# Start-up reordering of the conv and FFN kernel: A row sums moved to ScalarE, broadcast sums moved to the z banks, B transposes spread into the first body, steady-state splits reordered

A Trainium2 kernel in raw Bass, reviewed for correctness before it was run.

## The reference

~~~python
import numpy as np
import jax
import jax.numpy as jnp
def _softmax(x, axis=-1):
    return jax.nn.softmax(x, axis=axis)
def _gelu(x):
    return jax.nn.gelu(x, approximate=True)
def _silu(x):
    return jax.nn.silu(x)
def _sigmoid(x):
    return jax.nn.sigmoid(x)
def _layernorm(x, axis=-1, eps=1e-05):
    m = jnp.mean(x, axis=axis, keepdims=True)
    v = jnp.var(x, axis=axis, keepdims=True)
    return (x - m) / jnp.sqrt(v + eps)
def _scatter_add(tgt, idx, src, axis=0):
    return tgt.at[idx].add(src)
def _segment_sum(src, seg, n):
    return jax.ops.segment_sum(src, seg, n)
kernel_name = 'mk_adaln_ffn_d1_seqx_r4_bf0c65'
def setup_inputs(seed: int=0):
    np.random.seed(seed)
    _w = jnp.asarray
    def _rec_inputs():
        import jax
        import jax.numpy as jnp
        _rk = jax.random.key(seed)
        x = -0.000125 + 0.9999 * jax.random.normal(jax.random.fold_in(_rk, 1), (32, 64, 1024), jnp.float32)
        _lenS = 64 - jax.random.randint(jax.random.fold_in(_rk, 7), (32,), 0, max(1, 64 // 4) + 1, jnp.int32)
        _lenS2 = 64 - jax.random.randint(jax.random.fold_in(_rk, 8), (32,), 0, max(1, 64 // 4) + 1, jnp.int32)
        cond_128 = 0.0061147 + 1.02565 * jax.random.normal(jax.random.fold_in(_rk, 11), (32, 128), jnp.float32)
        fside_S_0 = -0.022604 + 0.987366 * jax.random.normal(jax.random.fold_in(_rk, 12), (64,), jnp.float32)
        return (x, cond_128, fside_S_0)
    x, cond_128, fside_S_0 = _rec_inputs()
    def _L0_cond_setup():
        import jax, jax.numpy as jnp
        import numpy as np
        from jax import lax
        N, C_IN, L = (32, 64, 1024)
        C_OUT, K, GROUPS = (64, 9, 4)
        C_DIM, PAD, STRIDE = (128, 4, 1)
        key = jax.random.key(seed)
        k1, k2, k3, k4, k5 = jax.random.split(key, 5)
        x = jax.random.normal(k1, (N, C_IN, L), dtype=jnp.float32)
        c = jax.random.normal(k2, (N, C_DIM), dtype=jnp.float32)
        weight = jax.random.normal(k3, (C_OUT, C_IN // GROUPS, K), dtype=jnp.float32)
        c_weight = jax.random.normal(k4, (C_OUT, C_DIM), dtype=jnp.float32)
        bias = jax.random.normal(k5, (C_OUT,), dtype=jnp.float32)
        return {'x': x, 'c': c, 'weight': weight, 'c_weight': c_weight, 'bias': bias}
    _L0_cond_all = _L0_cond_setup()
    _L0_cond_in = {k: v for k, v in _L0_cond_all.items() if k in ('weight', 'c_weight')}
    del _L0_cond_all
    def _L0_ffn_setup():
        import jax, jax.numpy as jnp
        import numpy as np
        IN_F = 1024
        OUT_F = 1024
        RANK = 8
        NUM_EXPERTS = 64
        TOP_K = 16
        ROUTER_DIM = 16
        ALPHA = 32
        SCALING = ALPHA / TOP_K
        BOTTLENECK = NUM_EXPERTS * RANK
        key = jax.random.key(seed)
        ks = jax.random.split(key, 5)
        x = jax.random.normal(ks[0], (4, 1024, IN_F), dtype=jnp.float32)
        bound_a = float(np.sqrt(6.0 / IN_F))
        A_w = jax.random.uniform(ks[1], (BOTTLENECK, IN_F), jnp.float32, -bound_a, bound_a)
        B_w = jax.random.normal(ks[2], (OUT_F, BOTTLENECK), dtype=jnp.float32) * 0.02
        Wq_w = jax.random.normal(ks[3], (ROUTER_DIM, IN_F), dtype=jnp.float32) * 0.02
        keys = jax.random.normal(ks[4], (NUM_EXPERTS, ROUTER_DIM), dtype=jnp.float32) * 0.01
        return {'x': x, 'A_w': A_w, 'B_w': B_w, 'Wq_w': Wq_w, 'keys': keys}
    _L0_ffn_all = _L0_ffn_setup()
    _L0_ffn_in = {k: v for k, v in _L0_ffn_all.items() if k in ('A_w', 'B_w', 'Wq_w', 'keys')}
    del _L0_ffn_all
    return {'x': x, 'cond_128': cond_128, 'fside_S_0': fside_S_0, 'L0_cond_weight': _L0_cond_in['weight'], 'L0_cond_c_weight': _L0_cond_in['c_weight'], 'L0_ffn_A_w': _L0_ffn_in['A_w'], 'L0_ffn_B_w': _L0_ffn_in['B_w'], 'L0_ffn_Wq_w': _L0_ffn_in['Wq_w'], 'L0_ffn_keys': _L0_ffn_in['keys']}
def reference(x, cond_128, fside_S_0, L0_cond_weight, L0_cond_c_weight, L0_ffn_A_w, L0_ffn_B_w, L0_ffn_Wq_w, L0_ffn_keys):
    import jax
    import jax.numpy as jnp
    def _L0_cond_ref(x, c, weight, c_weight, bias):
        import jax, jax.numpy as jnp
        import numpy as np
        from jax import lax
        N, C_IN, L = (32, 64, 1024)
        C_OUT, K, GROUPS = (64, 9, 4)
        C_DIM, PAD, STRIDE = (128, 4, 1)
        out = lax.conv_general_dilated(x, weight, window_strides=(STRIDE,), padding=[(PAD, PAD)], dimension_numbers=('NCH', 'OIH', 'NCH'), feature_group_count=GROUPS)
        ctx = jnp.einsum('nd,od->no', c, c_weight)
        out = out + ctx[:, :, None] + bias[None, :, None]
        return out
    def _L0_ffn_ref(x, A_w, B_w, Wq_w, keys):
        import jax, jax.numpy as jnp
        import numpy as np
        IN_F = 1024
        OUT_F = 1024
        RANK = 8
        NUM_EXPERTS = 64
        TOP_K = 16
        ROUTER_DIM = 16
        ALPHA = 32
        SCALING = ALPHA / TOP_K
        BOTTLENECK = NUM_EXPERTS * RANK
        q = jnp.einsum('bsd,rd->bsr', x, Wq_w)
        scores = jnp.einsum('bsr,er->bse', q, keys)
        top_vals, top_idx = jax.lax.top_k(scores, TOP_K)
        top_w = jax.nn.softmax(top_vals, axis=-1)
        gate = jnp.sum(jax.nn.one_hot(top_idx, NUM_EXPERTS, dtype=top_w.dtype) * top_w[..., None], axis=-2)
        z = jnp.einsum('bsd,nd->bsn', x, A_w)
        z = z.reshape(*z.shape[:-1], NUM_EXPERTS, RANK)
        z_gated = (z * gate[..., None]).reshape(*z.shape[:-2], BOTTLENECK)
        out = jnp.einsum('bsn,on->bso', z_gated, B_w) * SCALING
        return out
    x = x + _L0_ffn_ref(_L0_cond_ref(x, cond_128, L0_cond_weight, L0_cond_c_weight, fside_S_0), L0_ffn_A_w, L0_ffn_B_w, L0_ffn_Wq_w, L0_ffn_keys)
    return x
_drawn_inputs = setup_inputs
def setup_inputs(seed=0):
    import zlib
    import numpy as np
    out = dict(_drawn_inputs(seed))
    spreads = {}
    factors = {}
    for name, (base, spread) in spreads.items():
        noise = np.random.default_rng([zlib.crc32(name.encode()), seed]).standard_normal(out[name].shape)
        drawn = base * np.exp(spread * noise) if base else spread * noise
        out[name] = jnp.asarray(drawn.astype(out[name].dtype))
    for name, factor in factors.items():
        out[name] = (out[name] * factor).astype(out[name].dtype)
    return out
~~~

## The kernel before

This version passed the check below.

~~~python
from contextlib import ExitStack
import concourse.bass as bass
from concourse import mybir
ALU = mybir.AluOpType
ACT = mybir.ActivationFunctionType
F32 = mybir.dt.float32
F32R = mybir.dt.float32r
P = 128
TAKEN = -float(2**127)
SCALING = 2.0
def adaln_ffn(nc, x, cond, bias, conv_w, cond_w, A_w, B_w, Wq_w, keys, out):
    N, C, L = x.shape
    CO, CI, K = conv_w.shape
    G = C // CI
    PAD = K // 2
    R = 8
    NB = L // R
    NM = NB + 1
    LP = R * NM
    NT = N * C // P
    NN = P // C
    NG = NN * G
    J = A_w.shape[0]
    E, RD = keys.shape
    RANK = J // E
    JC = J // P
    JQ = J + RD
    HB = JQ // 2
    OC = L // P
    D = cond.shape[1]
    assert CI * R == P and NB == P and D == P and K <= R + 1 and C == 64 and NN == 2
    assert 2 * HB == JQ and HB <= 512 and HB % RANK == 0 and NT == 16
    x_v = x.rearrange("(i n) c l -> i (n c) l", n=NN)
    out_v = out.rearrange("(i n) c l -> i (n c) l", n=NN)
    with ExitStack() as ctx:
        def sb(name, shape, dt=F32):
            return ctx.enter_context(nc.sbuf_tensor(name, shape, dt))
        def ps(name, shape):
            return ctx.enter_context(nc.psum_tensor(name, shape, F32))
        def sem(name):
            return ctx.enter_context(nc.semaphore(name))
        ident = sb("ident", [P, P])
        ones = sb("ones", [P, P])
        x_all = sb("x_all", [P, NT, LP])
        x_cut = sb("x_cut", [P, R, NM])
        x_blk = sb("x_blk", [P, NG, NM])
        x_hi = sb("x_hi", [P, NG, NM], F32R)
        x_lo = sb("x_lo", [P, NG, NM], F32R)
        w_pad = sb("w_pad", [CO, CI, 3 * R])
        w_cut = sb("w_cut", [CO, 2, R, P])
        w_hi = sb("w_hi", [P, 2, G, R * CI], F32R)
        w_lo = sb("w_lo", [P, 2, G, R * CI], F32R)
        h_sb = sb("h_sb", [P, G, NN, NB])
        h_hi = sb("h_hi", [P, R, P], F32R)
        h_lo = sb("h_lo", [P, R, P], F32R)
        a_hi = sb("a_hi", [P, R, JQ], F32R)
        a_lo = sb("a_lo", [P, R, JQ], F32R)
        b_hi = sb("b_hi", [P, JC, L], F32R)
        b_lo = sb("b_lo", [P, JC, L], F32R)
        wq_nat = sb("wq_nat", [RD, L])
        keys_nat = sb("keys_nat", [E, RD])
        keys_t = sb("keys_t", [RD, E])
        cw_nat = sb("cw_nat", [P, D])
        cw_t = sb("cw_t", [D, P])
        c_nat = sb("c_nat", [N, D])
        c_t = sb("c_t", [D, N])
        bias2 = sb("bias2", [P, 1])
        u = sb("u", [P, NT])
        row_sum = sb("row_sum", [P, JC + 1])
        diag = sb("diag", [P, JQ])
        sum_bc = sb("sum_bc", [P, JQ])
        z_s = sb("z_s", [P, J])
        z_g = sb("z_g", [P, J])
        zt_hi = sb("zt_hi", [P, JC, P], F32R)
        zt_lo = sb("zt_lo", [P, JC, P], F32R)
        q_s = sb("q_s", [P, RD])
        q_t = sb("q_t", [RD, P])
        sc = sb("sc", [P, E])
        sc_a = sb("sc_a", [P, E])
        sc_b = sb("sc_b", [P, E])
        top_a = sb("top_a", [P, 8])
        top_b = sb("top_b", [P, 8])
        neg_max = sb("neg_max", [P, 1])
        e_all = sb("e_all", [P, E])
        e_top = sb("e_top", [P, E])
        e_sum = sb("e_sum", [P, 1])
        e_inv = sb("e_inv", [P, 1])
        o_sb = sb("o_sb", [P, L])
        A_AT, B_AT = NT - 2 * JC, NT - JC
        a_nat = x_all[:, A_AT:A_AT + JC, PAD:PAD + L]
        b_nat = x_all[:, B_AT:NT, PAD:PAD + L]
        p_conv = ps("p_conv", [P, 2, 512])
        p_z = ps("p_z", [P, 2, 512])
        p_out = ps("p_out", [P, 2, 512])
        p_t = ps("p_t", [P, 512])
        p_h = ps("p_h", [P, 512])
        QT, SC = slice(HB, HB + P), slice(HB + P, HB + P + E)
        CWT, CT, KT, U, WQT = (slice(a, a + n) for a, n in ((0, P), (128, N), (160, E), (224, N), (256, R * RD)))
        def a_bank(r):
            return (p_out[:, 0, :], p_out[:, 1, :], p_t[:])[r % 3]
        def tokens(h, n):
            return h[:, :, n * C:(n + 1) * C].rearrange("b r (g c) -> b g r c", c=CI)
        s_const = sem("s_const")
        s_iz = sem("s_iz")
        s_pads = sem("s_pads")
        s_wz = sem("s_wz")
        s_w = sem("s_w")
        s_small = [sem(f"s_small{k}") for k in range(6)]
        s_a = [sem(f"s_a{k}") for k in range(JC)]
        s_b = [sem(f"s_b{k}") for k in range(JC)]
        s_x0 = [sem(f"s_x0{k}") for k in range(4)]
        s_x = sem("s_x")
        s_cut = sem("s_cut")
        s_blk0 = [sem(f"s_blk0{g}") for g in range(G)]
        s_blk = sem("s_blk")
        s_xhi = sem("s_xhi")
        s_xlo = sem("s_xlo")
        s_wt = sem("s_wt")
        s_wc = sem("s_wc")
        s_whi = sem("s_whi")
        s_wlo = sem("s_wlo")
        s_st = sem("s_st")
        s_sc = sem("s_sc")
        s_up = sem("s_up")
        s_u = sem("s_u")
        s_at = sem("s_at")
        s_wqt = sem("s_wqt")
        s_wqhi = sem("s_wqhi")
        s_wqlo = sem("s_wqlo")
        s_ahi = sem("s_ahi")
        s_alo = sem("s_alo")
        s_rs = sem("s_rs")
        s_dg = sem("s_dg")
        s_bcp = sem("s_bcp")
        s_bc = sem("s_bc")
        s_bt = sem("s_bt")
        s_bhi = sem("s_bhi")
        s_blo = sem("s_blo")
        s_conv = sem("s_conv")
        s_hc = sem("s_hc")
        s_ht = sem("s_ht")
        s_hhi = sem("s_hhi")
        s_hlo = sem("s_hlo")
        s_zq = sem("s_zq")
        s_z = sem("s_z")
        s_zs = sem("s_zs")
        s_q = sem("s_q")
        s_qtp = sem("s_qtp")
        s_qt = sem("s_qt")
        s_scp = sem("s_scp")
        s_nm = sem("s_nm")
        s_e = sem("s_e")
        s_dve = sem("s_dve")
        s_alone = sem("s_alone")
        s_zg = sem("s_zg")
        s_ztp = sem("s_ztp")
        s_zthi = sem("s_zthi")
        s_ztlo = sem("s_ztlo")
        s_out = sem("s_out")
        s_osb = sem("s_osb")
        s_stored = sem("s_stored")
        block = ctx.enter_context(nc.Block())
        def real(t):
            return not isinstance(t, int) or 0 <= t < NT
        def after(eng, s, count):
            if not isinstance(count, int) or count > 0:
                eng.wait_ge(s, count)
        def real(t):
            return not isinstance(t, int) or 0 <= t < NT
        def after(eng, s, count):
            if not isinstance(count, int) or count > 0:
                eng.wait_ge(s, count)
        def splits(t):
            return t + G
        def w_shift(s, r):
            at = R * s - r + R
            return w_cut[:, s, r, :].rearrange("o (c p) -> o c p", p=R), w_pad[:, :, at:at + R]
        def by_phase(t):
            return x_all[:, t, :].rearrange("c (m p) -> c p m", p=R)
        def relay(eng, n, g, s):
            at = (n * G + g) * CI
            eng.dma_start(x_blk[:, g * NN + n, :], x_cut[at:at + CI]).then_inc(s, 16)
        @block.sync
        def _(sp):
            def load_x(t, s):
                sp.dma_start(x_all[:, t, PAD:PAD + L], x_v[t]).then_inc(s, 16)
            def load_a(c):
                sp.dma_start(a_nat[:, c, :], A_w[c * P:(c + 1) * P, :]).then_inc(s_a[c], 16)
            def relayout(t):
                sp.wait_ge(s_cut, t + 1)
                sp.wait_ge(s_xhi, splits(t - 1))
                sp.wait_ge(s_xlo, splits(t - 1))
                for g in range(G):
                    for n in range(NN):
                        relay(sp, n, g, s_blk)
            def body(i):
                if not isinstance(i, int):
                    sp.lower_val(splits(i + 1))
                    sp.lower_val(i + 3)
                if real(i + 2):
                    relayout(i + 2)
                if real(i + 4):
                    after(sp, s_x, 16 * i)
                    load_x(i + 4, s_x)
                if real(i - 1):
                    sp.wait_ge(s_osb, 2 * i)
                    sp.dma_start(out_v[i - 1], o_sb[:]).then_inc(s_stored, 16)
            load_x(0, s_x0[0])
            sp.wait_ge(s_wz, 1)
            sp.dma_start(w_pad[:, :, R:R + K], conv_w).then_inc(s_w, 16)
            load_a(0)
            load_a(1)
            load_a(2)
            sp.wait_ge(s_cut, 1)
            for g in range(G):
                if g == G // 2:
                    load_a(3)
                for n in range(NN):
                    relay(sp, n, g, s_blk0[g])
            load_x(1, s_x0[1])
            for k in range(JC):
                sp.dma_start(b_nat[:, k, :].rearrange("o (c j) -> o c j", c=2),
                             B_w[2 * k * P:2 * (k + 1) * P, :].rearrange("(c o) j -> o c j", c=2)).then_inc(s_b[k], 16)
                if k == 1:
                    relayout(1)
            load_x(2, s_x0[2])
            load_x(3, s_x0[3])
            body(0)
            body(1)
            sp.wait_ge(s_at, R)
            sp.wait_ge(s_bt, 2 * JC)
            sp.wait_ge(s_rs, JC)
            with sp.Fori(2, NT - 4) as i:
                body(i)
            for i in range(NT - 4, NT + 1):
                body(i)
            sp.wait_ge(s_stored, 16 * NT)
        @block.gpsimd
        def _(pool):
            nc.gpsimd.memset(ident[:], 0.0).then_inc(s_iz, 1)
            nc.gpsimd.memset(ones[:], 1.0).then_inc(s_const, 1)
            pool.wait_ge(s_iz, 1)
            nc.gpsimd.affine_select(out=ident[:], in_=ident[:], compare_op=ALU.not_equal, fill=1.0, base=0,
                                    pattern=[[-1, P]], channel_multiplier=1).then_inc(s_const, 1)
            pool.dma_start(wq_nat[:], Wq_w).then_inc(s_small[4], 16)
            for k in range(NN):
                pool.dma_start(cw_nat[k * CO:(k + 1) * CO, :], cond_w).then_inc(s_small[0], 16)
            pool.dma_start(c_nat[:], cond).then_inc(s_small[2], 16)
            pool.dma_start(keys_nat[:], keys).then_inc(s_small[3], 16)
            for k in range(NN):
                pool.dma_start(bias2[k * CO:(k + 1) * CO, :], bias.rearrange("(o a) -> o a", a=1)).then_inc(s_small[1], 16)
            pool.wait_ge(s_pads, 2)
            def cut(t):
                if isinstance(t, int):
                    pool.wait_ge(s_x0[t], 16)
                else:
                    pool.wait_ge(s_x, 16 * (t - 3))
                pool.wait_ge(s_blk, 16 * NG * (t - 1))
                nc.gpsimd.tensor_copy(x_cut[:], by_phase(t)).then_inc(s_cut, 1)
            cut(2)
            cut(3)
            with pool.Fori(4, NT) as t:
                cut(t)
        @block.scalar
        def _(act):
            def high(dst, src, s, scale=1.0):
                nc.scalar.activation(dst, src, ACT.Copy, scale=scale).then_inc(s, 1)
            def split_x(t):
                act.wait_ge(s_blk, 16 * NG * t)
                act.wait_ge(s_conv, 2 * t)
                high(x_hi[:], x_blk[:], s_xhi)
            def copy_h(t):
                for k in range(2):
                    act.wait_ge(s_conv, 2 * t + k + 1)
                    high(h_sb[:, k * G // 2:(k + 1) * G // 2], p_conv[:, k, :].rearrange("k (g n b) -> k g n b", n=NN, b=NB), s_hc)
            def split_h(t, n):
                act.wait_ge(s_ht, 2 * t + n + 1)
                high(tokens(h_hi, n), p_h[:].rearrange("b (g r c) -> b g r c", r=R, c=CI), s_hhi)
            def copy_q(i):
                act.wait_ge(s_qtp, i + 1)
                nc.scalar.activation(q_t[:], p_z[0:RD, 1, QT], ACT.Copy).then_inc(s_qt, 1)
            def exp(i):
                act.wait_ge(s_nm, i + 1)
                nc.scalar.activation(e_all[:], sc[:], ACT.Exp, bias=neg_max[:]).then_inc(s_e, 1)
            def body(i):
                if real(i - 1):
                    act.wait_ge(s_ztp, i)
                    after(act, s_out, 2 * (i - 1))
                    high(zt_hi[:], p_t[:].rearrange("j (c t) -> j c t", c=JC), s_zthi)
                if real(i):
                    copy_q(i)
                    exp(i)
                if real(i + 1):
                    copy_h(i + 1)
                if real(i + 2):
                    split_x(i + 2)
                if real(i + 1):
                    split_h(i + 1, 0)
                    split_h(i + 1, 1)
            def b_high(n):
                act.wait_ge(s_bt, n + 1)
                high(b_hi[:, n // 2, n % 2 * 512:(n % 2 + 1) * 512], p_out[:, n % 2, :], s_bhi, SCALING)
            act.wait_ge(s_w, 16)
            for r in range(R):
                dst, src = w_shift(1, r)
                high(dst, src, s_wc)
            for s in range(2):
                act.wait_ge(s_wt, s + 1)
                high(w_hi[:, s].rearrange("k g (r c) -> k r g c", c=CI),
                     p_out[:, s, :].rearrange("k (r g c) -> k r g c", g=G, c=CI), s_whi)
            act.wait_ge(s_st, 4)
            nc.scalar.activation(cw_t[:], p_t[:, CWT], ACT.Copy).then_inc(s_sc, 1)
            nc.scalar.activation(c_t[:], p_t[:, CT], ACT.Copy).then_inc(s_sc, 1)
            nc.scalar.activation(keys_t[:], p_t[0:RD, KT], ACT.Copy).then_inc(s_sc, 1)
            high(a_hi[:, :, J:JQ], p_t[:, WQT].rearrange("b (r q) -> b r q", q=RD), s_wqhi)
            for g in range(G):
                act.wait_ge(s_blk0[g], 16 * NN)
                high(x_hi[:, g * NN:(g + 1) * NN], x_blk[:, g * NN:(g + 1) * NN], s_xhi)
            copy_h(0)
            for r in range(R):
                act.wait_ge(s_at, r + 1)
                high(a_hi[:, r, 0:J], a_bank(r), s_ahi)
                if r < NN:
                    split_h(0, r)
            split_x(1)
            act.wait_ge(s_bcp, 1)
            nc.scalar.activation(sum_bc[:, 0:J], p_h[:], ACT.Copy).then_inc(s_bc, 1)
            nc.scalar.activation(sum_bc[:, J:JQ], p_t[:, 0:RD], ACT.Copy).then_inc(s_bc, 1)
            for n in range(2 * JC):
                if n == 4:
                    copy_q(0)
                if n == 6:
                    exp(0)
                b_high(n)
            copy_h(1)
            split_x(2)
            split_h(1, 0)
            split_h(1, 1)
            body(1)
            with act.Fori(2, NT - 2) as i:
                body(i)
            for i in range(NT - 2, NT + 1):
                body(i)
        @block.tensor
        def _(pe):
            def three(dst, s_hi, s_lo, m_hi, m_lo, first, last):
                nc.tensor.matmul(dst, s_hi, m_hi, start=first, stop=False)
                nc.tensor.matmul(dst, s_hi, m_lo, start=False, stop=False)
                return nc.tensor.matmul(dst, s_lo, m_hi, start=False, stop=last)
            def conv_group(g):
                k, at = g * 2 // G, g % (G // 2) * NN * NB
                for s in range(2):
                    blocks = (slice(None), slice(g * NN, (g + 1) * NN), slice(s, s + NB))
                    mm = three(p_conv[:, k, at:at + NN * NB], w_hi[:, s, g, :], w_lo[:, s, g, :],
                               x_hi[blocks], x_lo[blocks], s == 0, s == 1)
                if g % (G // 2) == G // 2 - 1:
                    mm.then_inc(s_conv, 1)
            def conv(t):
                pe.wait_ge(s_xhi, splits(t))
                pe.wait_ge(s_xlo, splits(t))
                for g in range(G):
                    conv_group(g)
            def turn_h(t, n):
                if n == 0:
                    pe.wait_ge(s_hc, 2 * (t + 1))
                else:
                    pe.wait_ge(s_hhi, 2 * t + 1)
                    pe.wait_ge(s_hlo, 2 * t + 1)
                for g in range(G):
                    mm = nc.tensor.transpose(p_h[:, g * P:(g + 1) * P], h_sb[:, g, n, :], ident[:])
                mm.then_inc(s_ht, 1)
            def z_bank(k, phases):
                for r in phases:
                    cols = slice(k * HB, (k + 1) * HB)
                    mm = three(p_z[:, k, 0:HB], h_hi[:, r, :], h_lo[:, r, :], a_hi[:, r, cols], a_lo[:, r, cols],
                               r == 0, r == R - 1)
                return mm
            def turn_q(i):
                pe.wait_ge(s_q, i + 1)
                pe.wait_ge(s_zs, 2 * i + 1)
                nc.tensor.transpose(p_z[0:RD, 1, QT], q_s[:], ident[:]).then_inc(s_qtp, 1)
            def scores(i):
                pe.wait_ge(s_qt, i + 1)
                nc.tensor.matmul(p_z[:, 1, SC], q_t[:], keys_t[:], start=True, stop=True).then_inc(s_scp, 1)
            def out_part(k, chunks):
                cols = slice(k * 512, (k + 1) * 512)
                for c in chunks:
                    mm = three(p_out[:, k, :], zt_hi[:, c, :], zt_lo[:, c, :], b_hi[:, c, cols], b_lo[:, c, cols],
                               c == 0, c == JC - 1)
                if c == JC - 1:
                    mm.then_inc(s_out, 1)
            def body(i):
                if real(i - 1):
                    pe.wait_ge(s_zg, i)
                    for c in range(JC):
                        mm = nc.tensor.transpose(p_t[:, c * P:(c + 1) * P], z_g[:, c * P:(c + 1) * P], ident[:])
                    mm.then_inc(s_ztp, 1)
                if real(i):
                    pe.wait_ge(s_hhi, 2 * (i + 1))
                    pe.wait_ge(s_hlo, 2 * (i + 1))
                    z_bank(1, range(R)).then_inc(s_zq, 1)
                    z_bank(0, range(R // 2))
                    turn_q(i)
                    z_bank(0, range(R // 2, R)).then_inc(s_z, 1)
                    scores(i)
                if real(i + 1):
                    conv(i + 1)
                if real(i - 1):
                    pe.wait_ge(s_zthi, i)
                    pe.wait_ge(s_ztlo, i)
                    after(pe, s_osb, 2 * (i - 1))
                    out_part(0, range(JC // 2))
                if real(i + 1):
                    turn_h(i + 1, 0)
                if real(i - 1):
                    out_part(0, range(JC // 2, JC))
                if real(i + 1):
                    turn_h(i + 1, 1)
                if real(i - 1):
                    out_part(1, range(JC))
            def turn_a(r):
                if r >= 3:
                    pe.wait_ge(s_ahi, r - 2)
                    pe.wait_ge(s_alo, r - 2)
                for c in range(JC):
                    if r == 0:
                        pe.wait_ge(s_a[c], 16)
                    mm = nc.tensor.transpose(a_bank(r)[:, c * P:(c + 1) * P],
                                             a_nat[:, c, :].rearrange("j (b r) -> j r b", r=R)[:, r, :], ident[:])
                mm.then_inc(s_at, 1)
            def turn_b(n):
                if n >= 2:
                    pe.wait_ge(s_bhi, n - 1)
                    pe.wait_ge(s_blo, n - 1)
                for c in range(4):
                    o = 4 * (n % 2) + c
                    if n < 2 and c % 2 == 0:
                        pe.wait_ge(s_b[o // 2], 16)
                    mm = nc.tensor.transpose(p_out[:, n % 2, c * P:(c + 1) * P],
                                             b_nat[:, o // 2, o % 2 * J + n // 2 * P:o % 2 * J + (n // 2 + 1) * P],
                                             ident[:])
                mm.then_inc(s_bt, 1)
            pe.wait_ge(s_const, 2)
            pe.wait_ge(s_wc, 2 * R)
            for s in range(2):
                for r in range(R):
                    mm = nc.tensor.transpose(p_out[:, s, r * CO:(r + 1) * CO], w_cut[:, s, r, :], ident[0:CO, 0:CO])
                mm.then_inc(s_wt, 1)
            pe.wait_ge(s_small[4], 16)
            for r in range(R):
                mm = nc.tensor.transpose(p_t[:, WQT.start + r * RD:WQT.start + (r + 1) * RD],
                                         wq_nat[:].rearrange("q (b r) -> q r b", r=R)[:, r, :], ident[0:RD, 0:RD])
            mm.then_inc(s_st, 1)
            pe.wait_ge(s_small[0], 32)
            nc.tensor.transpose(p_t[:, CWT], cw_nat[:], ident[:]).then_inc(s_st, 1)
            pe.wait_ge(s_small[2], 16)
            nc.tensor.transpose(p_t[:, CT], c_nat[:], ident[0:N, 0:N]).then_inc(s_st, 1)
            pe.wait_ge(s_small[3], 16)
            nc.tensor.transpose(p_t[0:RD, KT], keys_nat[:], ident[0:E, 0:E]).then_inc(s_st, 1)
            pe.wait_ge(s_sc, 3)
            pe.wait_ge(s_wqlo, 1)
            nc.tensor.matmul(p_t[:, U], cw_t[:], c_t[:], start=True, stop=True).then_inc(s_up, 1)
            pe.wait_ge(s_whi, 2)
            pe.wait_ge(s_wlo, 2)
            for g in range(G):
                pe.wait_ge(s_xhi, g + 1)
                pe.wait_ge(s_xlo, g + 1)
                conv_group(g)
            turn_a(0)
            turn_h(0, 0)
            turn_a(1)
            turn_h(0, 1)
            pe.wait_ge(s_u, NN)
            turn_a(2)
            pe.wait_ge(s_hhi, 2)
            pe.wait_ge(s_hlo, 2)
            for r in range(R):
                pe.wait_ge(s_ahi, r + 1)
                pe.wait_ge(s_alo, r + 1)
                z1 = z_bank(1, [r])
                z0 = z_bank(0, [r])
                if r + 3 < R:
                    turn_a(r + 3)
            z1.then_inc(s_zq, 1)
            z0.then_inc(s_z, 1)
            pe.wait_ge(s_dg, JC + 1)
            for c in range(JC):
                nc.tensor.matmul(p_h[:, c * P:(c + 1) * P], ones[:], diag[:, c * P:(c + 1) * P], start=True, stop=True)
            nc.tensor.matmul(p_t[:, 0:RD], ones[0:RD, :], diag[0:RD, J:JQ], start=True, stop=True).then_inc(s_bcp, 1)
            for n in range(2 * JC):
                if n == 4:
                    turn_q(0)
                if n == 6:
                    scores(0)
                turn_b(n)
            conv(1)
            turn_h(1, 0)
            turn_h(1, 1)
            pe.wait_ge(s_bhi, 2 * JC)
            pe.wait_ge(s_blo, 2 * JC)
            body(1)
            with pe.Fori(2, NT - 1) as i:
                body(i)
            body(NT - 1)
            body(NT)
        @block.vector
        def _(dve):
            def low(dst, src, hi, s):
                nc.vector.tensor_tensor(dst, src, hi.bitcast(F32), ALU.subtract).then_inc(s, 1)
            def cut(t):
                dve.wait_ge(s_x0[t], 16)
                nc.vector.tensor_copy(x_cut[:], by_phase(t)).then_inc(s_cut, 1)
            def split_x(t):
                dve.wait_ge(s_xhi, splits(t))
                low(x_lo[:], x_blk[:], x_hi[:], s_xlo)
            def split_h(t, n):
                dve.wait_ge(s_hhi, 2 * t + n + 1)
                low(tokens(h_lo, n), p_h[:].rearrange("b (g r c) -> b g r c", r=R, c=CI), tokens(h_hi, n), s_hlo)
            STEPS = 7
            def gate(i):
                def step(n):
                    dve.wait_ge(s_dve, STEPS * i + n)
                def step_alone(n):
                    step(n)
                    dve.sem_inc(s_alone, 1)
                dve.wait_ge(s_scp, i + 1)
                nc.vector.tensor_copy(sc[:], p_z[:, 1, SC]).then_inc(s_dve, 1)
                step_alone(1)
                nc.vector.max(top_a[:], sc[:]).then_inc(s_dve, 1)
                step(2)
                nc.vector.tensor_scalar(neg_max[:], top_a[:, 0:1], -1.0, None, ALU.mult).then_inc(s_nm, 1)
                nc.vector.match_replace(sc_a[:], top_a[:], sc[:], TAKEN).then_inc(s_dve, 1)
                step_alone(3)
                nc.vector.max(top_b[:], sc_a[:]).then_inc(s_dve, 1)
                step_alone(4)
                nc.vector.match_replace(sc_b[:], top_b[:], sc_a[:], TAKEN).then_inc(s_dve, 1)
                step(5)
                dve.wait_ge(s_e, i + 1)
                nc.vector.scalar_tensor_tensor(out=e_top[:], in0=sc_b[:], scalar=TAKEN, in1=e_all[:],
                                               op0=ALU.is_equal, op1=ALU.mult, accum_out=e_sum[:]).then_inc(s_dve, 1)
                step(6)
                nc.vector.reciprocal(e_inv[:], e_sum[:]).then_inc(s_dve, 1)
                step(7)
                dve.wait_ge(s_zs, 2 * (i + 1))
                nc.vector.scalar_tensor_tensor(
                    out=z_g[:].rearrange("t (e k) -> t e k", k=RANK),
                    in0=z_s[:].rearrange("t (e k) -> t e k", k=RANK), scalar=e_inv[:, 0:1],
                    in1=e_top[:].unsqueeze(2).to_broadcast([P, E, RANK]), op0=ALU.mult, op1=ALU.mult).then_inc(s_zg, 1)
            def add_u(i, dst, cols, src, s):
                nc.vector.scalar_tensor_tensor(out=dst, in0=sum_bc[:, cols], scalar=u[:, bass.ds(i, 1)], in1=src,
                                               op0=ALU.mult, op1=ALU.add).then_inc(s, 1)
            def z_out(i):
                dve.wait_ge(s_zq, i + 1)
                add_u(i, q_s[:], slice(J, JQ), p_z[:, 1, J - HB:HB], s_q)
                after(dve, s_zg, i)
                add_u(i, z_s[:, HB:J], slice(HB, J), p_z[:, 1, 0:J - HB], s_zs)
                dve.wait_ge(s_z, i + 1)
                add_u(i, z_s[:, 0:HB], slice(0, HB), p_z[:, 0, 0:HB], s_zs)
            def body(i):
                if real(i - 1):
                    dve.wait_ge(s_zthi, i)
                    low(zt_lo[:], p_t[:].rearrange("j (c t) -> j c t", c=JC), zt_hi[:], s_ztlo)
                if real(i):
                    z_out(i)
                    gate(i)
                if real(i + 2):
                    split_x(i + 2)
                if real(i + 1):
                    split_h(i + 1, 0)
                    split_h(i + 1, 1)
                if real(i - 1):
                    for k in range(2):
                        dve.wait_ge(s_out, 2 * (i - 1) + k + 1)
                        after(dve, s_stored, 16 * (i - 1))
                        cols = slice(k * 512, (k + 1) * 512)
                        nc.vector.tensor_tensor(
                            o_sb[:, cols], p_out[:, k, :],
                            x_all[:, bass.ds(i - 1, 1), PAD + k * 512:PAD + (k + 1) * 512].rearrange("t a l -> t (a l)"),
                            ALU.add).then_inc(s_osb, 1)
            def b_low(n):
                dve.wait_ge(s_bhi, n + 1)
                cols = slice(n % 2 * 512, (n % 2 + 1) * 512)
                nc.vector.scalar_tensor_tensor(out=b_lo[:, n // 2, cols], in0=p_out[:, n % 2, :], scalar=SCALING,
                                               in1=b_hi[:, n // 2, cols].bitcast(F32), op0=ALU.mult,
                                               op1=ALU.subtract).then_inc(s_blo, 1)
            nc.vector.memset(w_pad[:], 0.0).then_inc(s_wz, 1)
            nc.vector.memset(x_all[:, :, 0:PAD], 0.0).then_inc(s_pads, 1)
            nc.vector.memset(x_all[:, :, PAD + L:LP], 0.0).then_inc(s_pads, 1)
            dve.wait_ge(s_pads, 2)
            cut(0)
            dve.wait_ge(s_w, 16)
            for r in range(R):
                dst, src = w_shift(0, r)
                nc.vector.tensor_copy(dst, src).then_inc(s_wc, 1)
            for s in range(2):
                dve.wait_ge(s_whi, s + 1)
                low(w_lo[:, s].rearrange("k g (r c) -> k r g c", c=CI),
                    p_out[:, s, :].rearrange("k (r g c) -> k r g c", g=G, c=CI),
                    w_hi[:, s].rearrange("k g (r c) -> k r g c", c=CI), s_wlo)
            dve.wait_ge(s_wqhi, 1)
            low(a_lo[:, :, J:JQ], p_t[:, WQT].rearrange("b (r q) -> b r q", q=RD), a_hi[:, :, J:JQ], s_wqlo)
            for g in range(G):
                dve.wait_ge(s_xhi, g + 1)
                at = slice(g * NN, (g + 1) * NN)
                low(x_lo[:, at], x_blk[:, at], x_hi[:, at], s_xlo)
            dve.wait_ge(s_up, 1)
            dve.wait_ge(s_small[1], 32)
            for k in range(NN):
                rows = slice(k * CO, (k + 1) * CO)
                nc.vector.tensor_scalar(u[rows, :], p_t[rows, U].rearrange("c (i n) -> c n i", n=NN)[:, k, :],
                                        bias2[rows, 0:1], None, ALU.add).then_inc(s_u, 1)
            for r in range(R):
                dve.wait_ge(s_ahi, r + 1)
                low(a_lo[:, r, 0:J], a_bank(r), a_hi[:, r, 0:J], s_alo)
                if r < NN:
                    split_h(0, r)
                if r == 3:
                    cut(1)
            dve.wait_ge(s_const, 2)
            for c in range(JC + 1):
                rows, sums = (P, a_nat[:, c, :]) if c < JC else (RD, wq_nat[:])
                width = P if c < JC else RD
                nc.vector.tensor_reduce(row_sum[0:rows, c:c + 1], sums, mybir.AxisListType.X, ALU.add).then_inc(s_rs, 1)
                dve.wait_ge(s_rs, c + 1)
                nc.vector.tensor_scalar(diag[0:rows, c * P:c * P + width], ident[0:rows, 0:width],
                                        row_sum[0:rows, c:c + 1], None, ALU.mult).then_inc(s_dg, 1)
            dve.wait_ge(s_bc, 2)
            dve.wait_ge(s_u, 2)
            z_out(0)
            split_x(1)
            for n in range(2 * JC):
                if n == 6:
                    gate(0)
                b_low(n)
            split_x(2)
            split_h(1, 0)
            split_h(1, 1)
            body(1)
            with dve.Fori(2, NT - 2) as i:
                body(i)
            for i in range(NT - 2, NT + 1):
                body(i)
_INS = ["x", "cond_128", "fside_S_0", "L0_cond_weight", "L0_cond_c_weight", "L0_ffn_A_w", "L0_ffn_B_w",
        "L0_ffn_Wq_w", "L0_ffn_keys"]
def kernel(**inputs):
    import numpy as np
    import concourse.bacc as bacc
    from concourse.bass_utils import run_bass_kernel_spmd
    nc = bacc.Bacc("TRN2", target_bir_lowering=False, num_devices=1)
    arrays, args = {}, []
    for name in _INS:
        a = np.ascontiguousarray(inputs[name])
        arrays[f"in_{name}"] = a
        args.append(nc.dram_tensor(f"in_{name}", a.shape, mybir.dt.from_np(a.dtype), kind="ExternalInput").ap())
    shape = inputs["x"].shape
    args.append(nc.dram_tensor("out_dram", shape, F32, kind="ExternalOutput").ap())
    adaln_ffn(nc, *args)
    r = run_bass_kernel_spmd(nc, [arrays], core_ids=[0])
    return r.results[0]["out_dram"]
~~~

## The change

The change shortens the start-up and tightens the steady loop. The row sums of A come from ScalarE copies with an accumulator output instead of VectorE reductions, and their broadcast runs early through the still idle `p_z` banks. The eight B transposes are threaded through the last z phases, around the second tile's h transposes and into the first full body, so TensorE waits less. In the loop, ScalarE and VectorE split h before the next x, and one chunk of the second output half is issued ahead of the second h transpose.

~~~diff
--- before.py
+++ after.py
@@ -129,8 +129,9 @@
         s_wqlo = sem("s_wqlo")
         s_ahi = sem("s_ahi")
         s_alo = sem("s_alo")
         s_rs = sem("s_rs")
+        s_rq = sem("s_rq")
         s_dg = sem("s_dg")
         s_bcp = sem("s_bcp")
         s_bc = sem("s_bc")
         s_bt = sem("s_bt")
@@ -220,10 +221,9 @@
             load_x(1, s_x0[1])
             for k in range(JC):
                 sp.dma_start(b_nat[:, k, :].rearrange("o (c j) -> o c j", c=2),
                              B_w[2 * k * P:2 * (k + 1) * P, :].rearrange("(c o) j -> o c j", c=2)).then_inc(s_b[k], 16)
-                if k == 1:
-                    relayout(1)
+            relayout(1)
             load_x(2, s_x0[2])
             load_x(3, s_x0[3])
             body(0)
             body(1)
@@ -289,15 +289,17 @@
                     high(zt_hi[:], p_t[:].rearrange("j (c t) -> j c t", c=JC), s_zthi)
                 if real(i):
                     copy_q(i)
                     exp(i)
+                    if isinstance(i, int) and i == 1:
+                        b_high(6)
+                        b_high(7)
                 if real(i + 1):
                     copy_h(i + 1)
+                    split_h(i + 1, 0)
+                    split_h(i + 1, 1)
                 if real(i + 2):
                     split_x(i + 2)
-                if real(i + 1):
-                    split_h(i + 1, 0)
-                    split_h(i + 1, 1)
             def b_high(n):
                 act.wait_ge(s_bt, n + 1)
                 high(b_hi[:, n // 2, n % 2 * 512:(n % 2 + 1) * 512], p_out[:, n % 2, :], s_bhi, SCALING)
             act.wait_ge(s_w, 16)
@@ -307,36 +309,42 @@
             for s in range(2):
                 act.wait_ge(s_wt, s + 1)
                 high(w_hi[:, s].rearrange("k g (r c) -> k r g c", c=CI),
                      p_out[:, s, :].rearrange("k (r g c) -> k r g c", g=G, c=CI), s_whi)
+            for g in range(G):
+                act.wait_ge(s_blk0[g], 16 * NN)
+                high(x_hi[:, g * NN:(g + 1) * NN], x_blk[:, g * NN:(g + 1) * NN], s_xhi)
             act.wait_ge(s_st, 4)
             nc.scalar.activation(cw_t[:], p_t[:, CWT], ACT.Copy).then_inc(s_sc, 1)
             nc.scalar.activation(c_t[:], p_t[:, CT], ACT.Copy).then_inc(s_sc, 1)
             nc.scalar.activation(keys_t[:], p_t[0:RD, KT], ACT.Copy).then_inc(s_sc, 1)
             high(a_hi[:, :, J:JQ], p_t[:, WQT].rearrange("b (r q) -> b r q", q=RD), s_wqhi)
-            for g in range(G):
-                act.wait_ge(s_blk0[g], 16 * NN)
-                high(x_hi[:, g * NN:(g + 1) * NN], x_blk[:, g * NN:(g + 1) * NN], s_xhi)
+            for c in range(JC):
+                act.wait_ge(s_a[c], 16)
+                nc.scalar.activation(o_sb[:], a_nat[:, c, :], ACT.Copy, accum_out=row_sum[:, c:c + 1]).then_inc(s_rs, 1)
             copy_h(0)
             for r in range(R):
                 act.wait_ge(s_at, r + 1)
                 high(a_hi[:, r, 0:J], a_bank(r), s_ahi)
+                if r == 0:
+                    act.wait_ge(s_bcp, 1)
+                    nc.scalar.activation(sum_bc[:, 0:J], p_z[:, 0, :], ACT.Copy).then_inc(s_bc, 1)
+                    nc.scalar.activation(sum_bc[:, J:JQ], p_z[:, 1, 0:RD], ACT.Copy).then_inc(s_bc, 1)
                 if r < NN:
                     split_h(0, r)
-            split_x(1)
-            act.wait_ge(s_bcp, 1)
-            nc.scalar.activation(sum_bc[:, 0:J], p_h[:], ACT.Copy).then_inc(s_bc, 1)
-            nc.scalar.activation(sum_bc[:, J:JQ], p_t[:, 0:RD], ACT.Copy).then_inc(s_bc, 1)
-            for n in range(2 * JC):
-                if n == 4:
-                    copy_q(0)
-                if n == 6:
-                    exp(0)
+                if r == 4:
+                    split_x(1)
+            for n in range(3):
                 b_high(n)
+            copy_q(0)
+            exp(0)
             copy_h(1)
+            b_high(3)
+            b_high(4)
+            split_h(1, 0)
+            b_high(5)
+            split_h(1, 1)
             split_x(2)
-            split_h(1, 0)
-            split_h(1, 1)
             body(1)
             with act.Fori(2, NT - 2) as i:
                 body(i)
             for i in range(NT - 2, NT + 1):
@@ -402,8 +410,13 @@
                     z_bank(0, range(R // 2))
                     turn_q(i)
                     z_bank(0, range(R // 2, R)).then_inc(s_z, 1)
                     scores(i)
+                    if isinstance(i, int) and i == 1:
+                        turn_b(6)
+                        turn_b(7)
+                        pe.wait_ge(s_bhi, 2 * JC)
+                        pe.wait_ge(s_blo, 2 * JC)
                 if real(i + 1):
                     conv(i + 1)
                 if real(i - 1):
                     pe.wait_ge(s_zthi, i)
@@ -413,12 +426,13 @@
                 if real(i + 1):
                     turn_h(i + 1, 0)
                 if real(i - 1):
                     out_part(0, range(JC // 2, JC))
+                    out_part(1, range(1))
                 if real(i + 1):
                     turn_h(i + 1, 1)
                 if real(i - 1):
-                    out_part(1, range(JC))
+                    out_part(1, range(1, JC))
             def turn_a(r):
                 if r >= 3:
                     pe.wait_ge(s_ahi, r - 2)
                     pe.wait_ge(s_alo, r - 2)
@@ -456,23 +470,28 @@
             pe.wait_ge(s_small[2], 16)
             nc.tensor.transpose(p_t[:, CT], c_nat[:], ident[0:N, 0:N]).then_inc(s_st, 1)
             pe.wait_ge(s_small[3], 16)
             nc.tensor.transpose(p_t[0:RD, KT], keys_nat[:], ident[0:E, 0:E]).then_inc(s_st, 1)
-            pe.wait_ge(s_sc, 3)
-            pe.wait_ge(s_wqlo, 1)
-            nc.tensor.matmul(p_t[:, U], cw_t[:], c_t[:], start=True, stop=True).then_inc(s_up, 1)
             pe.wait_ge(s_whi, 2)
             pe.wait_ge(s_wlo, 2)
             for g in range(G):
                 pe.wait_ge(s_xhi, g + 1)
                 pe.wait_ge(s_xlo, g + 1)
                 conv_group(g)
+            pe.wait_ge(s_sc, 3)
+            pe.wait_ge(s_wqlo, 1)
+            nc.tensor.matmul(p_t[:, U], cw_t[:], c_t[:], start=True, stop=True).then_inc(s_up, 1)
             turn_a(0)
+            pe.wait_ge(s_dg, JC + 1)
+            for c in range(JC):
+                nc.tensor.matmul(p_z[:, 0, c * P:(c + 1) * P], ones[:], diag[:, c * P:(c + 1) * P], start=True, stop=True)
+            nc.tensor.matmul(p_z[:, 1, 0:RD], ones[0:RD, :], diag[0:RD, J:JQ], start=True, stop=True).then_inc(s_bcp, 1)
             turn_h(0, 0)
             turn_a(1)
             turn_h(0, 1)
             pe.wait_ge(s_u, NN)
             turn_a(2)
+            pe.wait_ge(s_bc, 2)
             pe.wait_ge(s_hhi, 2)
             pe.wait_ge(s_hlo, 2)
             for r in range(R):
                 pe.wait_ge(s_ahi, r + 1)
@@ -480,25 +499,28 @@
                 z1 = z_bank(1, [r])
                 z0 = z_bank(0, [r])
                 if r + 3 < R:
                     turn_a(r + 3)
+                else:
+                    if r + 3 == R:
+                        pe.wait_ge(s_ahi, R)
+                        pe.wait_ge(s_alo, R)
+                    turn_b(r + 3 - R)
             z1.then_inc(s_zq, 1)
             z0.then_inc(s_z, 1)
-            pe.wait_ge(s_dg, JC + 1)
-            for c in range(JC):
-                nc.tensor.matmul(p_h[:, c * P:(c + 1) * P], ones[:], diag[:, c * P:(c + 1) * P], start=True, stop=True)
-            nc.tensor.matmul(p_t[:, 0:RD], ones[0:RD, :], diag[0:RD, J:JQ], start=True, stop=True).then_inc(s_bcp, 1)
-            for n in range(2 * JC):
-                if n == 4:
-                    turn_q(0)
-                if n == 6:
-                    scores(0)
-                turn_b(n)
-            conv(1)
+            pe.wait_ge(s_xhi, splits(1))
+            pe.wait_ge(s_xlo, splits(1))
+            conv_group(0)
+            turn_q(0)
+            conv_group(1)
+            scores(0)
+            conv_group(2)
+            conv_group(3)
+            turn_b(3)
+            turn_b(4)
             turn_h(1, 0)
+            turn_b(5)
             turn_h(1, 1)
-            pe.wait_ge(s_bhi, 2 * JC)
-            pe.wait_ge(s_blo, 2 * JC)
             body(1)
             with pe.Fori(2, NT - 1) as i:
                 body(i)
             body(NT - 1)
@@ -562,15 +584,18 @@
                     low(zt_lo[:], p_t[:].rearrange("j (c t) -> j c t", c=JC), zt_hi[:], s_ztlo)
                 if real(i):
                     z_out(i)
                     gate(i)
-                if real(i + 2):
-                    split_x(i + 2)
+                    if isinstance(i, int) and i == 1:
+                        b_low(6)
+                        b_low(7)
                 if real(i + 1):
                     split_h(i + 1, 0)
                     split_h(i + 1, 1)
                 if real(i - 1):
                     for k in range(2):
+                        if k == 1 and real(i + 2):
+                            split_x(i + 2)
                         dve.wait_ge(s_out, 2 * (i - 1) + k + 1)
                         after(dve, s_stored, 16 * (i - 1))
                         cols = slice(k * 512, (k + 1) * 512)
                         nc.vector.tensor_tensor(
@@ -608,34 +633,39 @@
             for k in range(NN):
                 rows = slice(k * CO, (k + 1) * CO)
                 nc.vector.tensor_scalar(u[rows, :], p_t[rows, U].rearrange("c (i n) -> c n i", n=NN)[:, k, :],
                                         bias2[rows, 0:1], None, ALU.add).then_inc(s_u, 1)
+            nc.vector.tensor_reduce(row_sum[0:RD, JC:JC + 1], wq_nat[:], mybir.AxisListType.X, ALU.add).then_inc(s_rq, 1)
+            dve.wait_ge(s_const, 2)
+            for c in range(JC + 1):
+                rows, width = (P, P) if c < JC else (RD, RD)
+                if c < JC:
+                    dve.wait_ge(s_rs, c + 1)
+                else:
+                    dve.wait_ge(s_rq, 1)
+                nc.vector.tensor_scalar(diag[0:rows, c * P:c * P + width], ident[0:rows, 0:width],
+                                        row_sum[0:rows, c:c + 1], None, ALU.mult).then_inc(s_dg, 1)
+                if c == 1:
+                    cut(1)
             for r in range(R):
                 dve.wait_ge(s_ahi, r + 1)
                 low(a_lo[:, r, 0:J], a_bank(r), a_hi[:, r, 0:J], s_alo)
                 if r < NN:
                     split_h(0, r)
-                if r == 3:
-                    cut(1)
-            dve.wait_ge(s_const, 2)
-            for c in range(JC + 1):
-                rows, sums = (P, a_nat[:, c, :]) if c < JC else (RD, wq_nat[:])
-                width = P if c < JC else RD
-                nc.vector.tensor_reduce(row_sum[0:rows, c:c + 1], sums, mybir.AxisListType.X, ALU.add).then_inc(s_rs, 1)
-                dve.wait_ge(s_rs, c + 1)
-                nc.vector.tensor_scalar(diag[0:rows, c * P:c * P + width], ident[0:rows, 0:width],
-                                        row_sum[0:rows, c:c + 1], None, ALU.mult).then_inc(s_dg, 1)
+                if r == 4:
+                    split_x(1)
+            for n in range(3):
+                b_low(n)
             dve.wait_ge(s_bc, 2)
             dve.wait_ge(s_u, 2)
             z_out(0)
-            split_x(1)
-            for n in range(2 * JC):
-                if n == 6:
-                    gate(0)
-                b_low(n)
+            gate(0)
+            b_low(3)
+            b_low(4)
+            split_h(1, 0)
+            b_low(5)
+            split_h(1, 1)
             split_x(2)
-            split_h(1, 0)
-            split_h(1, 1)
             body(1)
             with dve.Fori(2, NT - 2) as i:
                 body(i)
             for i in range(NT - 2, NT + 1):
~~~

## The check

The check is the build for the chip, then a run in the instruction-level simulator with its race detector on. The run must end, and the outputs must be finite and agree with the reference within bounds. The ways it can end:

A. it passes
B. a data race: two accesses to the same memory (SBUF, PSUM or DRAM) that nothing orders, a PSUM bank conflict among them
C. a semaphore race: a wait that different increments can meet, or an increment or clear that is not ordered with a wait and can change what the wait sees
D. deadlock or hang: instructions wait on each other for ever, whether the build finds the cycle, the simulator stops, or the run times out
E. NaN or inf turns up in an output or on the way
F. wrong values: finite, but they differ from the reference by more than the check allows
G. a read of memory that was never written or still holds another tile's data, or an access out of bounds
H. the build refuses the kernel: no space, an operand or instruction that the hardware rules do not allow, or a check of the builder such as low-precision accumulation
I. the chip stops the program with an error

## The review, before the run

**ScalarE dump into `o_sb` (least trusted).** Four `nc.scalar.activation(o_sb[:], a_nat[:, c, :], ACT.Copy, accum_out=row_sum[:, c:c + 1])` write all of `o_sb` in turn. Only `s_a[c]` waits stand between them, and these order nothing against the previous activation. This is a write-after-write on one engine.
- The Trainium skill page on PSUM calls ScalarE's queue strict FIFO. The hazard measured on the VectorE page is a same-engine read after write.
- No instruction reads the dump. VectorE's first real write of `o_sb` follows its waits up to `s_rs` 4, so the cross-engine side is ordered.
- What remains is whether the detector demands a semaphore for a same-engine overwrite. The old kernel has no unsynchronised case to compare with.

**`row_sum` and `diag`.** ScalarE writes columns 0–3. VectorE writes column 4 under its own `s_rq`, so `s_rs` keeps one producer. VectorE waits `s_rs` c+1, or `s_rq` 1, before each `diag` multiply. `wq_nat` is covered through `s_small[4]`, `s_st` and `s_wqhi`.

**`a_nat` reuse.** SP waits `s_at` 8, `s_bt` 8 and `s_rs` 4 before its loop. `load_x(8)` therefore follows both the transposes and ScalarE's reads.

**Broadcast in `p_z`.** PE waits `s_dg` 5, writes both banks and raises `s_bcp`. ScalarE copies them out, and PE waits `s_bc` 2 before `z_bank`. In between PE touches only `p_h`, `p_out[:, 1]` and `p_t`. No cycle: `s_dg` needs `s_rs` 4, which ScalarE issues before `copy_h(0)`, and `s_up`, which PE issues before `turn_a(0)`.

**`p_t`.** The U matmul waits `s_sc` 3 and `s_wqlo` 1. `turn_a(2)` waits `s_u` 2.

**Earlier `cut(1)`.** It overwrites `x_cut` while tile 0 relays could be reading it. VectorE has already waited `s_xhi` 4, and ScalarE reached that only after every `s_blk0[g]` hit 32. Pool's `cut(2)` follows `s_blk` 128, hence `relayout(1)`, hence `s_cut` 2.

**`turn_b` counts.**
- `turn_b(0)` waits `s_ahi` 8 and `s_alo` 8, so `a_bank(6)` and `a_bank(7)` have been read.
- `turn_b(n)` for n≥2 waits `s_bhi` and `s_blo` n-1, so the bank's previous use is drained.
- ScalarE order is `b_high` 0–2, `copy_q(0)`, `exp(0)`, `copy_h(1)`, 3, 4, `split_h(1,0)`, 5, `split_h(1,1)`. VectorE runs `b_low` 0–2, `z_out(0)`, `gate(0)`, 3, 4, `split_h(1,0)`, 5, `split_h(1,1)`. PE runs `turn_b(3)`, `turn_b(4)`, `turn_h(1,0)`, `turn_b(5)`, `turn_h(1,1)`. Every wait points backwards.
- In body(1), `turn_b(6)` needs 5 and `turn_b(7)` needs 6, both reached in the prologue. PE then waits for 8, supplied after `exp(1)` and `gate(1)`, which need only `scores(1)`, already issued.

**`then_inc` on `z1` and `z0`.** It is attached after `turn_b(2)` is emitted. The old code already attached `z1` late. `turn_b(2)` needs only `b_high(0)` and `b_low(0)`, neither of which waits for `s_zq`.

**conv(1) split around `turn_q` and `scores`.** `p_conv` was released by `s_hc` 2 in `turn_h(0,0)`. `turn_q` waits `s_zs` 1, so bank 1 has been read.

**Steady loop.** ScalarE `split_x(i+2)` waits `s_blk` 128(i+2) and `s_conv` 2(i+2). VectorE follows it through `s_xhi`, between the two output halves. The first half needs only `s_out` from PE's same body and `s_stored` 16(i-1) from SP's previous body, so there is no cycle. x splits cover tiles 3 to 15 exactly: body(1), then the loop over 2..13, with `real(i + 2)` false at 14.

**`out_part(1, range(1))`.** It starts the group at c=0. The rest continues with `start=False` and increments `s_out` once at c=3. The `s_osb` 2(i-1) wait covers both output banks, and `turn_h` uses `p_h`.

**Numerics.** A's row sums change only summation order and feed z, not q, so top-k selection is unaffected. `diag`, `sum_bc` and both `p_z` ranges are written before being read. One semaphore is added, about 77 in all.

Chances: A 58%, B 28%, C 2%, D 4%, E 1%, F 3%, G 1%, H 2%, I 1%.

Forecast: A

## The result

The version failed with a data race.

~~~text
RaceCondition: Single-core race (core 0)
WRITE(o_sb) without proper synchronization with prior op WRITE(o_sb) which is Activation instruction #19, but this WRITE is only synchronized with Activation instructions through #8.
Prior Instruction I-274 : ACT Activation wait:S[s_a0]>=16 out=[dt.float32@o_sb_set:[[1024, 128], [1, 1024]], dt.float32@row_sum_set:[[5, 128], [1, 1]]] in=[dt.float32@x_all_set+8260:[[16512, 128], [1, 1024]], 0, 1, 0] func=ActivationFunctionType.Copy  update:S[s_rs]++1
Current Instruction I-276 : ACT Activation wait:S[s_a1]>=16 out=[dt.float32@o_sb_set:[[1024, 128], [1, 1024]], dt.float32@row_sum_set+1:[[5, 128], [1, 1]]] in=[dt.float32@x_all_set+9292:[[16512, 128], [1, 1024]], 0, 1, 0] func=ActivationFunctionType.Copy  update:S[s_rs]++1
~~~

## The repair

A later version passed the same check. Against the failing version:

~~~diff
--- before.py
+++ after.py
@@ -320,7 +320,7 @@
             high(a_hi[:, :, J:JQ], p_t[:, WQT].rearrange("b (r q) -> b r q", q=RD), s_wqhi)
             for c in range(JC):
                 act.wait_ge(s_a[c], 16)
-                nc.scalar.activation(o_sb[:], a_nat[:, c, :], ACT.Copy, accum_out=row_sum[:, c:c + 1]).then_inc(s_rs, 1)
+                nc.scalar.activation(b_hi[:, c, :], a_nat[:, c, :], ACT.Copy, accum_out=row_sum[:, c:c + 1]).then_inc(s_rs, 1)
             copy_h(0)
             for r in range(R):
                 act.wait_ge(s_at, r + 1)
~~~

## Why

**The fault.** The new loop gives four activations one scratch destination:

`nc.scalar.activation(o_sb[:], a_nat[:, c, :], ACT.Copy, accum_out=row_sum[:, c:c + 1]).then_inc(s_rs, 1)`

The only wait between two of them is `act.wait_ge(s_a[c], 16)`. It says that a DMA of A has landed and nothing about the previous activation. Each trip writes the whole of `o_sb` on all 128 partitions, so every pair overlaps completely. The `accum_out` columns differ and do not overlap: the tool prints `row_sum_set` and `row_sum_set+1`.

**How the message arises.** The prior instruction waits on `s_a0`, so it is trip c = 0. The current one waits on `s_a1`, so it is trip c = 1. ScalarE's activations count as follows:
- #1–#8: the shifted weight copies, incrementing `s_wc`.
- #9–#10: `w_hi`.
- #11–#14: the four `x_hi` groups.
- #15–#17: `cw_t`, `c_t`, `keys_t`.
- #18: the Wq part of `a_hi`.
- #19: the c = 0 row sum, as the message says.

"Through #8" also follows from the code. TensorE passes `pe.wait_ge(s_wc, 2 * R)`, that is 16: eight increments from VectorE and eight from ScalarE. It then raises `s_wt`, on which ScalarE waits, so ScalarE learns that its own #1–#8 are complete.

No later wait brings back more. `s_blk0` comes from relays that follow VectorE's `cut(0)`. `s_st` comes from transposes that TensorE issues before it waits on `s_whi`. `s_a` comes from loads that wait at most for `s_wz` and `s_cut`, both raised by VectorE. At #20, ScalarE therefore has no semaphore evidence that #19 has finished. Issue order on ScalarE did not count as such evidence here, and the detector reports the overlapping write.

**The repair.** The one changed line sends each dump to `b_hi[:, c, :]`. The four destinations are now disjoint slices, so no two row-sum activations share bytes, and no wait is added.

The later overwrite by `b_high(n)` is ordered. The dumps raise `s_rs`, VectorE waits on it up to 4 before the `diag` multiplies, and TensorE waits `s_dg` for 5 before the broadcast. `turn_b` comes later on TensorE and raises `s_bt`, on which `b_high` waits. VectorE and TensorE read `b_hi` only after `s_bhi`. The overlap is removed, not hidden.

The rest of the change is untouched by the repair: the broadcast in `p_z`, the spread of `turn_b`, the earlier `cut(1)`, the split convolution and the reordered splits. The later version passed the same check with all of it in place.

**Not settled.** The tool stopped at the first pair. By the code, c = 2 and c = 3 overwrite in the same way, but no report shows them. Keeping `o_sb` and waiting for `s_rs` to reach c before trips c > 0 should also order the writes (not run).

## On a chip

Probably only the checker objects: nothing reads the dump in `o_sb`, and VectorE's first real write there follows its waits on `s_rs` up to 4, so the order of the four dumps cannot reach a result. This rests on the code; no run on a chip is shown.

## The review in hindsight

The review put this place first, described the missing order correctly and gave B 28%, but forecast A. The step that went wrong is "What remains is whether the detector demands a semaphore for a same-engine overwrite. The old kernel has no unsynchronised case to compare with."

It leaned on strict FIFO order and on the dump never being read. FIFO describes the queue and does not show that the earlier write has completed. The second argument bears on harm, not on what the check calls a race.

TensorE's accumulating matmuls do overwrite one PSUM region without waits. On the other engines the absence of an unsynchronised case was some evidence, yet it was treated as neutral. In the passing kernel GpSimd clears `ident`, executes `pool.wait_ge(s_iz, 1)`, and only then reads and overwrites `ident` with `affine_select` on the same engine. VectorE likewise waits on its own `s_dve` at each `step(n)` of `gate`. These cases also read what was written, so they do not settle a pure overwrite, but such waits on an engine's own completions suggest that the check may require them.

Listing what each ScalarE wait proves about ScalarE's own completed instructions would have stopped at the eight `s_wc` increments, well before the first row sum.

## What to carry to other kernels

When an instruction is used only for its accumulator output, treat its discarded main output as a real write, and ask what orders it against the previous write to the same scratch. In this check, two overlapping ScalarE writes needed a semaphore path that shows the earlier one complete; issue order and the absence of a reader did not count. TensorE's accumulating matmuls into one PSUM region passed without such waits, so the rule is not shown for every engine. Disjoint scratch slices remove the overlap between the dumps; check as well that the buffer's earlier accesses are ordered before the dumps and its next real writer behind them.
